# A change to a kernel

A Trainium2 kernel in raw Bass. Each change is traced through the code before it is run; then its result is given, and at the end why.

## The inputs

The reference program's inputs, by name, type and shape:

~~~text
L0_attn_x: float32 [4, 512, 512]
L0_attn_in_proj_w: float32 [2048, 512]
L0_attn_conv_w: float32 [1024, 4]
L0_attn_conv_b: float32 [1024]
L0_attn_x_proj_w: float32 [1296, 1024]
L0_attn_dt_proj_w: float32 [16, 16]
L0_attn_dt_proj_b: float32 [16]
L0_attn_A_log: float32 [16]
L0_attn_D: float32 [16]
L0_attn_out_proj_w: float32 [512, 1024]
L0_ffn_Wr: float32 [16, 512]
L0_ffn_br: float32 [16]
L0_ffn_W1: float32 [2048, 512]
L0_ffn_W2: float32 [512, 2048]
L1_attn_w_qkv: float32 [1536, 512]
L1_attn_w_proj: float32 [512, 512]
L1_attn_b_proj: float32 [512]
L1_ffn_Wg: float32 [8, 512, 512]
L1_ffn_Wu: float32 [8, 512, 512]
L1_ffn_Wd: float32 [8, 512, 512]
L1_ffn_Ga: float32 [2, 512, 64]
L1_ffn_Gb: float32 [2, 64, 512]
L1_ffn_Ua: float32 [2, 512, 64]
L1_ffn_Ub: float32 [2, 64, 512]
L1_ffn_Da: float32 [2, 512, 64]
L1_ffn_Db: float32 [2, 64, 512]
L1_ffn_Wr: float32 [512, 8]
L1_ffn_temperature: float32 [1]
~~~

## The kernel

This version passes the check below. Parts that the changes do not touch are left out, as marked.

~~~python
import math
from contextlib import ExitStack
import concourse.bass as bass
from concourse import mybir
F32 = mybir.dt.float32
F32R = mybir.dt.float32r
ALU = mybir.AluOpType
ACT = mybir.ActivationFunctionType
AX_X = mybir.AxisListType.X
P = 128
NB, SEQ, DM = 4, 512, 512
TOK = NB * SEQ
NCH = TOK // P
CPB = SEQ // P
# ... lines 15 to 19 left out
TAPS = 4
# ... lines 21 to 27 left out
    def sb(self, name, shape, dt=F32):
        return self.ctx.enter_context(self.nc.sbuf_tensor(f"{self.tag}_{name}", shape, dt))
    def ps(self, name, shape):
        return self.ctx.enter_context(self.nc.psum_tensor(f"{self.tag}_{name}", shape, F32))
    def sem(self, name):
        self.sems.append(self.nc.alloc_semaphore(f"{self.tag}_{name}"))
        return self.sems[-1]
# ... lines 35 to 41 left out
        self.eng, self.sem, self.per, self.base, self.k = eng, sem, per, 0, 0
# ... lines 43 to 60 left out
def in_proj(nc, t, ident, pre, x0, wdt, per_head):
    with ExitStack() as ctx:
        k = Kit(nc, ctx, "in")
        MT = 2 * IT
        GRP = 4
# ... lines 66 to 76 left out
        acc = k.ps("acc", [P, 4, 512])
# ... lines 78 to 195 left out
        def _(act):
# ... lines 197 to 206 left out
            def batch(b, first):
                for j in range(IT):
# ... lines 209 to 211 left out
                    nc.scalar.activation(conv[:, j % 2], acc[:, 2 * j % 4], ACT.Identity,
                                         bias=cb[:, j:j + 1], scale=cw[:, j, TAPS - 1:TAPS]).then_inc(s_c, 1)
# ... lines 214 to 221 left out
                    nc.scalar.activation(out_z[:, j % 2], acc[:, 2 * j % 4 + 1], ACT.Silu).then_inc(s_zo, 1)
# ... lines 223 to 283 left out
def inverse_deviation(nc, pool, mv, rstd, const, s_mv, s_eps, s_rstd, n):
    pool.wait_ge(s_mv, n)
    nc.gpsimd.tensor_tensor(rstd, mv[:, 1:2], const[:, 0:1], ALU.add).then_inc(s_eps, 1)
    pool.wait_ge(s_eps, n)
    nc.gpsimd.tensor_tensor(rstd, rstd, const[:, 1:2], ALU.pow).then_inc(s_rstd, 1)
# ... lines 289 to 293 left out
def ssd_phase(nc, t, ident, pre, x0, wdt, per_head):
    with ExitStack() as ctx:
# ... lines 296 to 311 left out
        rr = k.sb("rr", [P, DM])
# ... lines 313 to 333 left out
        rstd, const = k.sb("rstd", [P, 1]), k.sb("const", [P, 2])
# ... lines 335 to 345 left out
        s_const, s_tri = k.sem("constants_ready"), k.sem("triangles_ready")
# ... lines 347 to 384 left out
        def _(sp):
# ... lines 386 to 399 left out
            def step(g, slot, turn, first, left):
# ... lines 401 to 407 left out
                if not first:
                    sp.wait_ge(s_x1, g)
                    sp.dma_start(t["x1"][bass.ds(g * P - P, P), :], rr[:]).then_inc(s_out, 16)
# ... lines 411 to 415 left out
            sp.dma_start(t["x1"][TOK - P:TOK, :], rr[:]).then_inc(s_out, 16)
            sp.wait_ge(s_out, 16 * NCH)
        @block.gpsimd
        def _(pool):
            nc.gpsimd.memset(ones[:], 1.0).then_inc(s_const, 1)
            nc.gpsimd.memset(a_rep[:], 0.0).then_inc(s_const, 1)
            nc.gpsimd.memset(keep[:], 1.0).then_inc(s_const, 1)
            nc.gpsimd.memset(const[:, 0:1], EPS).then_inc(s_const, 1)
            nc.gpsimd.memset(const[:, 1:2], -0.5).then_inc(s_const, 1)
            pool.wait_ge(s_const, 3)
# ... lines 426 to 429 left out
            nc.gpsimd.memset(keep[:, CPB - 1::CPB], 0.0).then_inc(s_const, 1)
            nc.gpsimd.memset(state[:], 0.0).then_inc(s_const, 1)
            pool.wait_ge(s_const, 7)
# ... lines 433 to 469 left out
        def _(act):
# ... lines 471 to 486 left out
            def sums(c, first=False):
# ... lines 488 to 495 left out
                nc.scalar.activation(d_lhs[:], raw(c_two[:]), ACT.Identity, bias=PLUS, scale=MINUS).then_inc(s_dl, 1)
            def clamp(c, first=False):
# ... lines 498 to 502 left out
                nc.scalar.activation(decay[:].rearrange("p h l -> p (h l)"), pd[:].rearrange("p q n -> p (q n)"),
                                     ACT.Relu, scale=-1.0).then_inc(s_rel, 1)
            def decay_exp(c):
                act.wait_ge(s_rel, c + 1)
                nc.scalar.activation(decay[:], decay[:], ACT.Exp, scale=-1.0).then_inc(s_dec, 1)
# ... lines 508 to 552 left out
        def _(pe):
# ... lines 554 to 594 left out
            def step(g, slot, turn, first, left):
                if first:
                    pe.wait_ge(s_const, 7)
# ... lines 598 to 660 left out
            for kt in range(IT):
# ... lines 662 to 668 left out
                if kt == 4:
                    pe.wait_ge(s_tri, 2)
                    pe.wait_ge(s_const, 7)
# ... lines 672 to 675 left out
        def _(dve):
# ... lines 677 to 684 left out
            def masks():
# ... lines 686 to 694 left out
                dve.wait_ge(s_const, 7)
# ... lines 696 to 772 left out
            def residual_sum(g, first=False):
# ... lines 774 to 777 left out
                tt(rr[:], pc[:], res[:], ALU.add).then_inc(s_rr, 1)
# ... lines 779 to 781 left out
            def normalize(g):
                dve.wait_ge(s_rstd, g + 1)
                ts(rr[:], rr[:], mv[:, 0:1], rstd[:], ALU.subtract, ALU.mult).then_inc(s_x1, 1)
# ... lines 785 to 829 left out
def inverse_deviations(nc, pool, mv, rstd, minus_half, s_eps, s_rstd, n):
    nc.gpsimd.tensor_scalar(rstd, mv[:, :, 1], EPS, None, ALU.add).then_inc(s_eps, 1)
    pool.wait_ge(s_eps, n)
    nc.gpsimd.tensor_tensor(rstd, rstd, minus_half, ALU.pow).then_inc(s_rstd, 1)
def ffn_phase(nc, t, ident, acc, gated, w_qkv=None):
    with ExitStack() as ctx:
# ... lines 836 to 838 left out
        NE = 8 if gated else 16
# ... lines 840 to 857 left out
        GRP = CPB
        lg, pr, sel, gold = (k.sb(n, [P, GRP, NE]) for n in ("lg", "pr", "sel", "gold"))
# ... lines 860 to 862 left out
        stats, mv, rstd = k.sb("stats", [P, CPB, 6]), k.sb("mv", [P, CPB, 2]), k.sb("rstd", [P, CPB])
# ... lines 864 to 877 left out
        s_lg, s_lgc = k.sem("logits_summed"), k.sem("logits_copied")
        s_lgT, s_wts = k.sem("logits_turned"), k.sem("logits_on_tokens")
# ... lines 880 to 893 left out
        def _(sp):
# ... lines 895 to 901 left out
            if not gated:
                for c in range(CPB):
                    sp.dma_start(acc[:, c], t["x1"][c * P:(c + 1) * P, :]).then_inc(s_x0[c], 16)
            sp.dma_start(rw_raw[:], t[TAG + "router"]).then_inc(s_small, 16)
# ... lines 906 to 908 left out
            sp.dma_start(up_raw[:], t[TAG + "up"][0]).then_inc(s_lu, 16)
# ... lines 910 to 912 left out
            sp.wait_ge(s_wts, 1)
# ... lines 914 to 933 left out
            if gated:
                for ch in range(NCH):
                    sp.wait_ge(s_norm, ch + 1)
                    sp.dma_start(t["out"][ch // CPB, bass.ts(ch % CPB, P)], acc[:, ch]).then_inc(s_out, 16)
# ... lines 938 to 965 left out
        def _(act):
            def turned_logits(b):
                act.wait_ge(s_lg, b + 1)
# ... lines 969 to 1015 left out
            def router_functions(n, part):
                if not gated and part == 0:
                    act.wait_ge(s_z, n + 1)
                    nc.scalar.activation(pr[:], lg[:], ACT.Exp).then_inc(s_e, 1)
                if gated and part == 0:
                    act.wait_ge(s_z, 2 * n + 1)
                    nc.scalar.activation(pr[:], lg[:], ACT.Sigmoid).then_inc(s_e, 1)
                if gated and part == 1:
                    act.wait_ge(s_z, 2 * n + 2)
                    nc.scalar.activation(sel[:], lg[:], ACT.Exp, scale=-1 / 0.1).then_inc(s_e, 1)
                    nc.scalar.activation(pr[:], lg[:], ACT.Exp, scale=-1 / 0.3).then_inc(s_e, 1)
# ... lines 1027 to 1032 left out
        def _(pe):
            def logits(b):
                pe.wait_ge(s_rwlo, 1)
                pe.wait_ge(s_xlo, b * KT + KT)
                for kt in range(KT):
                    x = bass.ts(b, SEQ)
                    pe.matmul(pu[0:2 * NE, b], rw[:, kt], xc_hi[:, kt, x], start=kt == 0, stop=False)
                    ins = pe.matmul(pu[0:NE, b], rw[:, kt, 0:NE], xc_lo[:, kt, x], start=False, stop=kt == KT - 1)
                ins.then_inc(s_lg, 1)
# ... lines 1042 to 1062 left out
            ins.then_inc(s_wts, 1)
            def merge(e, i, before):
                if i == 0:
                    pe.wait_ge(s_lora, 64 * e + 64)
                    pe.wait_ge(s_lgc, 1)
# ... lines 1068 to 1112 left out
        def _(dve):
# ... lines 1114 to 1141 left out
            dve.wait_ge(s_wts, 1)
            parts = pd[:, 0, 0:NCH * 2 * NE].rearrange("p (c e) -> p c e", c=NCH)
            link(nc.vector.tensor_copy(wts[:], parts[:, :, 0:NE]))
            tt_(wts[:], wts[:], parts[:, :, NE:2 * NE], ALU.add).then_inc(s_lgc, 1)
            dve.wait_ge(s_lgc, 1)
# ... lines 1147 to 1155 left out
            def router_blocks(n, part):
                w = wts[:, n * GRP:(n + 1) * GRP]
                if part == 0:
                    link(tt_(w, w, rb[:].unsqueeze(1).broadcast_to([P, GRP, NE]), ALU.add))
                    link(red(sum1[:], w, AX_X, ALU.max))
                    tt_(lg[:], w, over(sum1[:], NE), ALU.subtract).then_inc(s_z, 1)
# ... lines 1162 to 1172 left out
            def router_golden(n, part):
                w = wts[:, n * GRP:(n + 1) * GRP]
                if part == 0:
                    if n == 0:
                        link(nc.vector.reciprocal(rb[:], rb[:]))
                    ts(lg[:], w, rb[:], None, ALU.mult).then_inc(s_z, 1)
                if part == 1:
# ... lines 1180 to 1185 left out
                    tt_(lg[:], lg[:], cmp1[:, :, 0], ALU.max).then_inc(s_z, 1)
# ... lines 1187 to 1192 left out
                if part == 3:
# ... lines 1194 to 1202 left out
                    link(tt_(gold[:], gold[:], over(sum2[:], NE), ALU.mult))
                    link(tt_(gold[:], gold[:], sel[:], ALU.add))
                    inverse_of_sum(gold[:])
                    for unit_, expert, size in ORDER:
                        link(tt_(w[:, :, unit_:unit_ + size], gold[:, :, expert:expert + size],
                                 over(sum1[:], size), ALU.mult))
# ... lines 1209 to 1212 left out
            def add_down(m, f, tt, u, stats_after=False):
                for c in range(CPB):
# ... lines 1215 to 1220 left out
                    stt(out=acc[:, ch], in0=pd[:, c], scalar=w, in1=acc[:, ch],
                        op0=ALU.mult, op1=ALU.add).then_inc(s_acc, 1)
                    if stats_after:
# ... lines 1224 to 1226 left out
                        nc.vector.bn_stats(stats[:, c], acc[:, ch]).then_inc(s_bn, 1)
            def finish(n, part):
                if part == 0:
# ... lines 1230 to 1232 left out
                    for c in range(CPB):
                        nc.vector.bn_stats(stats[:, c], acc[:, n * CPB + c]).then_inc(s_bn, 1)
# ... lines 1235 to 1240 left out
                if part >= 2:
                    for c in (2 * part - 4, 2 * part - 3):
                        ch = n * CPB + c
                        ts(acc[:, ch], acc[:, ch], mv[:, c, 0:1], rstd[:, c:c + 1], ALU.subtract,
# ... lines 1245 to 1289 left out
    return pe.matmul(out, ll, rh, start=False, stop=True, skip_group_check=True)
class Map:
# ... lines 1292 to 1299 stand in the diff
        k = Kit(nc, ctx, "attn")
        AH, AD = 16, 32
# ... lines 1302 to 1308 left out
        NE, R = 8, 64
        SLOTS = 2 * NE
        PC = 2 * CPB
        GOLD_C, GOLD_LO, GOLD_HI = 0.36787944117144233, 0.5 - 0.28768207245178085, 0.5
        ORDER = ((0, 2, 3), (3, 0, 2), (5, 5, 3))
        LORA = (6, 7, 8, 9)
        MERGING, TURNING, SCORING, RANKING = (5, 6, 7, 8), 10, 11, 12
# ... lines 1316 to 1323 stand in the diff
        wq_hi, wq_lo = (at_a.sb(n, [P, KT, 3 * DM], F32R) for n in ("wq_hi", "wq_lo"))
        wp_hi, wp_lo = (at_a.sb(n, [P, KT, DM], F32R) for n in ("wp_hi", "wp_lo"))
        qT = at_a.sb("qT", [P, CPB, G, P])
        ax_hi, ax_lo = (at_a.sb(n, [P, KT, P], F32R) for n in ("x_hi", "x_lo"))
        aq = at_a.sb("q", [P, DM])
        vo = at_a.sb("vo", [P, G, VW])
        kk = at_a.sb("k", [P, DM])
        o = at_a.sb("o", [P, G, HG, AD])
        o_hi, o_lo = (at_a.sb(n, [P, KT, P], F32R) for n in ("o_hi", "o_lo"))
        bd = at_a.sb("bd", [P, G, OW])
        bias = at_a.sb("bias", [P, DM])
        rr = at_a.sb("rr", [P, DM])
# ... lines 1336 to 1342 stand in the diff
        part_b = lambda m, n, i: m.sb(f"{n}{i}", [P, 2, SEQ], F32R)
        s3 = at_m.sb("s3", [P, 2, 2, P])
        for i in range(7):
            a_hi[i] = part_a(at_m, "a_hi", i)
        for i in range(7):
            b_hi[i], b_lo[i] = part_b(at_m, "b_hi", i), part_b(at_m, "b_lo", i)
        dn_lo = at_m.sb("dn_lo", [P, 2, 2, DM], F32R)
        h_hi, h_lo = (at_m.sb(n, [P, 2, 2 * SEQ], F32R) for n in ("h_hi", "h_lo"))
# ... lines 1351 to 1360 stand in the diff
        xr = at_m.sb("xr", [P, KT, 2 * SEQ])
        up_raw = at_m.sb("up_raw", [P, 2, 2, 2, KT, P])
        for i in range(7):
            a_lo[i] = part_a(at_m, "a_lo", i)
        wts = at_m.sb("wts", [P, NCH, NE])
        rw_raw = at_m.sb("rw_raw", [P, KT, NE])
# ... lines 1367 to 1373 stand in the diff
        scratch = up_raw[:, 1].rearrange("p i m k c -> p (i m k c)")
        first_cmp = [scratch[:, i * DM:(i + 1) * DM].rearrange("p (c i j) -> p c i j", c=PC, i=NE) for i in (0, 1)]
        first_log = [scratch[0:2 * NE, i * DM:(i + 1) * DM] for i in (2, 3)]
# ... lines 1377 to 1382 left out
        pt, pq, pk, pv = (k.ps(n, [P, 512]) for n in ("pt", "pq", "pk", "pv"))
        pvk, po = k.ps("pvk", [P, 2, 512]), k.ps("po", [P, 2, 512])
        X, Y, Z = (lambda i: pvk[:, i]), (lambda i: (pt, pk)[i][:]), (lambda i: po[:, i])
        ring_bank = (pv, pq)
# ... lines 1387 to 1389 left out
        s_const = k.sem("attn_constants_ready")
# ... lines 1391 to 1397 left out
        s_o, s_od = k.sem("out_summed"), k.sem("out_ready")
        s_oT, s_ohi, s_olo = k.sem("out_transposed"), k.sem("out_hi_ready"), k.sem("out_lo_ready")
# ... lines 1400 to 1405 stand in the diff
        s_ld = k.sem("down_loaded")
        s_lora = k.sem("lora_loaded")
        s_mst = k.sem("merged_stored")
        s_mem = k.sem("constants_ready")
        s_et, s_xr = k.sem("x_turned"), k.sem("x_turned_ready")
        s_lg, s_lgc, s_lgt, s_wts = (k.sem(n) for n in ("logits_summed", "logits_copied", "logits_on_tokens",
# ... lines 1412 to 1444 left out
        at = lambda n, *which: isinstance(n, int) and n in which
# ... lines 1446 to 1459 left out
        def _(sp):
            sp.dma_start(bias[:], t["proj_b"]).then_inc(s_bias, 16)
# ... lines 1462 to 1477 left out
            for n in range(2 * SLOTS):
# ... lines 1479 to 1498 left out
                if n == SLOTS + 1:
                    for ch in range(PC):
                        sp.wait_ge(s_norm, ch + 1)
                        sp.dma_start(t["out"][ch // CPB, bass.ts(ch % CPB, P)], acc[:, ch]).then_inc(s_out, 16)
            for ch in range(PC, NCH):
                sp.wait_ge(s_norm, ch + 1)
                sp.dma_start(t["out"][ch // CPB, bass.ts(ch % CPB, P)], acc[:, ch]).then_inc(s_out, 16)
            sp.wait_ge(s_out, 16 * NCH)
        @block.gpsimd
        def _(pool):
            nc.gpsimd.memset(vo[:, :, P:VW], 1.0).then_inc(s_vones, 1)
# ... lines 1510 to 1519 stand in the diff
            nc.gpsimd.memset(lower[:], 1.0).then_inc(s_mem, 1)
            pool.wait_ge(s_mem, 2)
            nc.gpsimd.affine_select(out=lower[:], in_=lower[:], compare_op=ALU.is_ge, fill=0.0, base=-1,
                                    pattern=[[1, NE], [-1, NE]], channel_multiplier=0).then_inc(s_mem, 1)
            def with_bias(n):
                pool.wait_ge(s_xT, n + 1)
# ... lines 1526 to 1531 stand in the diff
                if part == 0:
                    pool.wait_ge(s_lu[par], 16 * turn + 16)
# ... lines 1534 to 1551 left out
            def x_sums(pair, part):
                b11, b12, b21, b22 = (block_b(kh, b) for kh in range(2) for b in range(2))
                if part == 0:
                    if pair == 0:
                        pool.wait_ge(s_xr, PC)
                    pool.wait_ge(s_blo, 7 * pair + 1)
                    tt(b11, b12, b11, ALU.subtract).then_inc(s_bsum, 1)
                if part == 1:
                    pool.wait_ge(s_blo, 7 * pair + 3)
                    tt(b11, b22, b11, ALU.subtract).then_inc(s_bsum, 1)
# ... lines 1562 to 1567 stand in the diff
            def hidden_low(n, tile):
                (m, b), src = tile, {(0, 0): c_t[0][:, 0], (1, 0): c_t[1][:, 0], (1, 1): c_t[2][:, 0],
                                     (0, 1): c_last[:]}[tile]
# ... lines 1571 to 1573 left out
            def deviations(pair):
                pool.wait_ge(s_mv, PC * pair + PC)
                nc.gpsimd.tensor_scalar(rstd[:], mv[:, :, 1], EPS, None, ALU.add).then_inc(s_eps, 1)
                pool.wait_ge(s_eps, pair + 1)
                nc.gpsimd.tensor_tensor(rstd[:, 0:CPB], rstd[:, 0:CPB], minus_half[:], ALU.pow)
                nc.gpsimd.tensor_tensor(rstd[:, CPB:PC], rstd[:, CPB:PC], minus_half[:], ALU.pow).then_inc(s_rstd, 1)
            def slot(n, u, s):
# ... lines 1581 to 1587 left out
                if at(n, SLOTS - 1):
                    x_sums(1, 0)
# ... lines 1590 to 1592 left out
                if at(n, SLOTS - 1):
                    x_sums(1, 1)
# ... lines 1595 to 1600 stand in the diff
                if n >= CPB and n != NCH - 1:
                    deviation(n - CPB)
                if n == 2 * CPB - 1:
                    weight_sums(0, 0, 0, 0)
                if n == 2 * CPB:
                    weight_sums(0, 0, 0, 1)
# ... lines 1607 to 1617 stand in the diff
            hidden_low(LAST, (0, 1))
            deviations(1)
        @block.scalar
        def _(act):
            def cut_x(n):
# ... lines 1623 to 1625 left out
                nc.scalar.activation(ax_hi[:].rearrange("p k n -> p (k n)"), pt[:], ACT.Copy).then_inc(s_xhi, 1)
            def cut_out(m):
# ... lines 1628 to 1633 stand in the diff
                nc.scalar.activation(xr[:, :, bass.ts(ch, P)], pt[:].rearrange("p (k n) -> p k n", k=KT),
                                     ACT.Copy).then_inc(s_xr, 1)
            def logits_copy(b):
                rows = 2 * NE if b == 0 else NE
                act.wait_ge(s_lg, b + 1)
                nc.scalar.activation(first_log[b][0:rows], pt[0:rows], ACT.Copy).then_inc(s_lgc, 1)
            def chunk(n):
# ... lines 1641 to 1643 left out
                    act.wait_ge(s_qT, n)
                nc.scalar.activation(aq[:], pq[:], ACT.Relu).then_inc(s_qr, 1)
# ... lines 1646 to 1653 stand in the diff
                nc.scalar.activation(kk[:], pk[:], ACT.Relu).then_inc(s_kr, 1)
                act.wait_ge(s_qT, n + 1)
                if m >= 0:
                    act.wait_ge(s_o, m + 1)
                nc.scalar.activation(qT[:, n % CPB].rearrange("p g n -> p (g n)"), pq[:], ACT.Copy).then_inc(s_qTc, 1)
                if len(turns) > 1:
# ... lines 1660 to 1665 stand in the diff
                    act.wait_ge(s_w, 16)
                    nc.scalar.activation(wp_hi[:], wp_raw[:], ACT.Copy).then_inc(s_whi, 1)
# ... lines 1668 to 1683 left out
            def x_high(pair, q):
# ... lines 1685 to 1690 left out
                elif q == 0:
                    act.wait_ge(s_xr, CPB)
# ... lines 1693 to 1697 left out
                elif q == 6:
                    act.wait_ge(s_xr, PC)
# ... lines 1700 to 1724 left out
            def router_functions(pair, part):
                if part == 0:
                    act.wait_ge(s_z, 2 * pair + 1)
                    nc.scalar.activation(pr[:], lg[:], ACT.Sigmoid).then_inc(s_e, 1)
                if part == 1:
                    act.wait_ge(s_z, 2 * pair + 2)
                    nc.scalar.activation(sel[:], lg[:], ACT.Exp, scale=-1 / 0.1).then_inc(s_e, 1)
                    nc.scalar.activation(pr[:], lg[:], ACT.Exp, scale=-1 / 0.3).then_inc(s_e, 1)
# ... lines 1733 to 1736 left out
            def slot(n, u, s):
# ... lines 1738 to 1750 left out
                if at(n, SLOTS - 1):
                    x_high(1, 0)
# ... lines 1753 to 1758 stand in the diff
                    following(0, 1, 2, 3)
                if at(n, RANKING):
                    router_functions(1, 0)
# ... lines 1762 to 1775 left out
                if at(n, RANKING):
                    router_functions(1, 1)
# ... lines 1778 to 1790 left out
            for n in range(NCH):
# ... lines 1792 to 1801 left out
                    up_high(0, 0, 0, 2)
                    up_high(0, 0, 0, 3)
# ... lines 1804 to 1822 stand in the diff
        @block.tensor
        def _(pe):
            pe.sem_inc(s_oT, 1)
            pe.sem_inc(s_p, 1)
            def turn_x(n):
                if n:
                    pe.wait_ge(s_xlo, n)
                for kt in range(KT):
                    ins = pe.transpose(pt[:, bass.ts(kt, P)], acc[:, n, bass.ts(kt, P)], ident[:])
                ins.then_inc(s_xT, 1)
            def ahead_x(i):
                ch = sum(AHEAD.values(), ())[i]
                if i:
                    pe.wait_ge(s_xr, i)
                pe.wait_ge(s_ln, ch + 2)
                for kt in range(KT):
                    ins = pe.transpose(pt[:, bass.ts(kt, P)], acc[:, ch, bass.ts(kt, P)], ident[:])
                ins.then_inc(s_et, 1)
            def qkv(i, sem, cut_first):
                if cut_first:
                    pe.wait_ge(s_wlo, i + 2)
                for kt in range(KT):
                    ins = product(pe, (pq, pk, pv)[i][:], (ax_hi[:, kt], ax_lo[:, kt]),
# ... lines 1846 to 1848 left out
            def turn_q(n):
                pe.wait_ge(s_qr, n + 1)
                for g in range(G):
                    ins = pe.transpose(pq[:, bass.ts(g, P)], aq[:, bass.ts(g, P)], ident[:])
# ... lines 1853 to 1860 left out
            def attend(m):
                pe.wait_ge(s_od, m + 1)
                for g in range(G):
                    ins = pe.matmul(po[:, g // 2, (g % 2) * 256:(g % 2) * 256 + OW], qT[:, m % CPB, g], bd[:, g],
                                    start=True, stop=True)
                ins.then_inc(s_o, 1)
# ... lines 1867 to 1877 left out
            class Ring:
                def __init__(self):
                    self.base, self.off = 0, 0
                def enter(self, n):
                    self.base, self.off = ring_of(n), 0
                    self.odd = self.base % 2 if isinstance(self.base, int) else 1
# ... lines 1884 to 1887 left out
            ring = Ring()
            def up(n, q, i):
                bank, first = ((X, True), (Y, True), (X, False), (Z, True), (X, False), (Z, False), (X, False))[q]
                if i == 0:
                    pe.wait_ge(s_alo, 7 * n + q + 1)
                    if q == 1 and at(n, 0):
                        pe.wait_ge(s_lgt, 1)
                    if at(n, 0, SLOTS):
                        pe.wait_ge(s_blo, 7 * (n // SLOTS) + B_TURN[q])
                sem, count = ((s_silu, 4 * n) if i == 0 else (s_h, 4 * n), (s_c11, 2 * n - 1 + i), (s_e1, 2 * n + 1 + i),
                              (s_c21, 2 * n - 1 + i), (s_u2, 2 * n + 1 + i), (s_c22, 2 * n + 1 + i),
                              (s_u4, 2 * n + 1 + i))[q]
                reach(pe, sem, count)
                for kt in range(2):
                    ins = accumulate(pe, bank(i), (a_hi[q][:, i, kt], a_lo[q][:, i, kt]),
                                     (b_hi[q][:, kt], b_lo[q][:, kt]), first and kt == 0)
                ins.then_inc(s_up, 1)
            def down(n, par, c):
# ... lines 1906 to 1912 left out
                bank = ring.bank()
# ... lines 1914 to 1917 left out
            def merge(n, j):
                e, s = (n - LORA[0]) // 2, n % 2
                bank = ring.bank()
# ... lines 1921 to 1933 left out
            def turn(j):
                bank = ring.bank()
                if j == 0:
                    pe.wait_ge(s_ln, NCH + 1)
                for c in range(CPB):
                    ins = pe.transpose(bank[:, bass.ts(c, P)], acc[:, PC + (j // KT) * CPB + c, bass.ts(j % KT, P)], ident[:])
                ins.then_inc(s_ring, 1)
            def logits(bank, b):
                for kt in range(KT):
                    ins = pe.matmul(bank[0:NE], rw_raw[:, kt], xr[:, kt, bass.ts(b, SEQ)], start=kt == 0, stop=kt == KT - 1)
                return ins
# ... lines 1945 to 1950 left out
            def turn_logits(bank, log_t, parts=False):
                for c in range(PC):
                    w = 2 * NE if parts and c < CPB else NE
                    ins = pe.transpose(bank[:, c * 2 * NE:c * 2 * NE + w], log_t[c // CPB][0:w, bass.ts(c % CPB, P)],
                                       ident[0:w, 0:w])
                return ins
            def extras(n, c):
# ... lines 1958 to 1962 left out
                if at(n, SCORING) and c < 2:
                    if c == 0:
                        pe.wait_ge(s_free, ring_of(SCORING))
                    logits(ring.bank(), c).then_inc(s_ring, 1)
                if at(n, SCORING) and c == 2:
                    pe.wait_ge(s_free, ring_of(SCORING) + 3)
                    turn_logits(ring.bank(), log_t).then_inc(s_ring, 1)
            def slot(n, u, s):
                ring.enter(n)
                for q in range(7):
                    for i in range(2):
                        if not (at(n, 0) and (q, i) in FIRST):
                            up(n, q, i)
# ... lines 1976 to 1979 left out
            def chunk(n):
# ... lines 1981 to 1986 left out
                if m >= 0:
                    if c == 0:
                        pe.wait_ge(s_bd, b)
                    attend(m)
                    pe.wait_ge(s_olo, m + 1)
# ... lines 1992 to 2001 stand in the diff
                turn_q(n)
# ... lines 2003 to 2015 stand in the diff
                    pe.wait_ge(s_vr, n)
                qkv(2, s_v, n == 0)
# ... lines 2018 to 2020 left out
                if n < NCH - 1:
                    if turns:
# ... lines 2023 to 2028 stand in the diff
                if n == 0:
                    pe.wait_ge(s_vones, 1)
                add_vk(n, c)
                if m >= 0:
                    if n == CPB:
                        pe.wait_ge(s_wlo, 5)
                    project(m, pv)
            turn_x(0)
            for n in range(NCH):
# ... lines 2038 to 2053 stand in the diff
            ring.enter(LAST + 1)
            for c in range(PC):
                down(LAST, LAST % 2, c)
        @block.vector
        def _(dve):
            division = Chain(dve, c_div, 2)
            flat = lambda ap: ap.rearrange("p k n -> p (k n)")
            for sem in (s_od, s_olo, s_pa, s_ln):
                dve.sem_inc(sem, 1)
            def low_x(n):
                dve.wait_ge(s_xhi, n + 1)
                tt_(flat(ax_lo[:]), pt[:], raw(flat(ax_hi[:])), ALU.subtract).then_inc(s_xlo, 1)
            def norm_in(m, bank):
                dve.wait_ge(s_p, m + 1 + 1)
                dve.wait_ge(s_ln, m + 1)
                dve.wait_ge(s_xb, m + 1)
                tt_(rr[:], bank[:], acc[:, m], ALU.add).then_inc(s_pa, 1)
                dve.wait_ge(s_pa, m + 1 + 1)
                layer_norm_stats(nc, dve, rr[:], astats[:], amv[:], s_abn, s_amv, m + 1, s_bias)
            def norm_out(m):
                dve.wait_ge(s_arstd, m + 1)
                ts(acc[:, m], rr[:], amv[:, 0:1], arstd[:], ALU.subtract, ALU.mult).then_inc(s_ln, 1)
            def divide(m):
                division.round(m)
                dve.wait_ge(s_o, m + 1)
                outs = po[:].rearrange("p t (g n) -> p (t g) n", g=2)
                division.link(ts(den[:], outs[:, :, P:OW], AEPS, None, ALU.add))
                division.link(nc.vector.reciprocal(den[:], den[:]))
                dve.wait_ge(s_oT, m + 1)
                for g in range(G):
                    ins = tt_(o[:, g], outs[:, g, 0:P].rearrange("p (h d) -> p h d", h=HG),
                              den[:, g].unsqueeze(2).broadcast_to([P, HG, AD]), ALU.mult)
                ins.then_inc(s_od, 1)
            def low_out(m):
                dve.wait_ge(s_ohi, m + 1)
# ... lines 2089 to 2095 stand in the diff
                for i in range(2):
                    two = pvk[:, i].rearrange("p (g n) -> p g n", g=2)
# ... lines 2098 to 2102 left out
            def chunk(n):
                m = n - CPB
                if m >= 0:
                    divide(m)
                if n == TOKENS_AT:
# ... lines 2108 to 2113 stand in the diff
                nc.vector.tensor_copy(vo[:, :, 0:P], pv[:].rearrange("p (g n) -> p g n", g=G)).then_inc(s_vr, 1)
                if m >= 0:
                    low_out(m)
# ... lines 2117 to 2123 left out
                if m >= 0 and n < NCH - 1:
                    norm_in(m, pv)
                    norm_out(m)
# ... lines 2127 to 2130 left out
            over = lambda ap, n: ap.unsqueeze(2).broadcast_to([P, ap.shape[1], n])
# ... lines 2132 to 2136 left out
            def x_low(pair, q):
                src = {0: block_b(0, 0), 1: block_b(1, 0), 4: block_b(0, 0), 2: block_b(0, 0), 3: block_b(0, 1),
                       5: block_b(1, 0), 6: block_b(1, 1)}[q]
                dve.wait_ge(s_bhi, 7 * pair + B_TURN[q])
                tt_(b_lo[q][:], src, raw(b_hi[q][:]), ALU.subtract).then_inc(s_blo, 1)
# ... lines 2142 to 2144 left out
            class Ring:
                def __init__(self):
                    self.base, self.off = 0, 0
                def enter(self, n):
                    self.base, self.off = ring_of(n), 0
                    self.odd = self.base % 2 if isinstance(self.base, int) else 1
# ... lines 2151 to 2154 left out
            ring = Ring()
            def add_down(c, pair, w):
                bank = ring.bank()
                ch = PC * pair + c
                reach(dve, s_free, ring.base + ring.off - 8)
                stt(out=acc[:, ch], in0=bank, scalar=wts[:, ch, w] if isinstance(w, slice) else wts[:, ch, bass.ds(w, 1)],
                    in1=acc[:, ch], op0=ALU.mult, op1=ALU.add).then_inc(s_free, 1)
            def merge(n, j):
                bank = ring.bank()
# ... lines 2164 to 2174 left out
            def extras(n, c):
# ... lines 2176 to 2178 left out
                if at(n, TURNING):
                    bank = ring.bank()
                    nc.vector.tensor_copy(xr[:, c % KT, bass.ts(c // KT, SEQ)], bank).then_inc(s_free, 1)
                if at(n, SCORING) and c < 2:
                    bank = ring.bank()
                    dve.wait_ge(s_hlo, 4 * n)
                    nc.vector.tensor_copy(log_t[c][0:NE], bank[0:NE]).then_inc(s_free, 1)
                if at(n, SCORING) and c == 2:
                    bank = ring.bank()
                    nc.vector.tensor_copy(wts[:, PC:NCH], on_tokens(bank)[:, :, 0:NE]).then_inc(s_free, 1)
                    dve.wait_ge(s_free, ring.base + ring.off)
            on_tokens = lambda bank: bank[:, 0:PC * 2 * NE].rearrange("p (c e) -> p c e", c=PC)
# ... lines 2191 to 2198 left out
            def ranks(p, cmp1, cmp2):
                pj = p.unsqueeze(2).broadcast_to([P, PC, NE, NE])
                pi = p.unsqueeze(3).broadcast_to([P, PC, NE, NE])
# ... lines 2202 to 2209 left out
            def router(pair, part):
                cmp1, cmp2 = first_cmp if pair == 0 else (cmp_1, cmp_2)
                w = wts[:, pair * PC:(pair + 1) * PC]
                if part == 0:
                    if pair == 0:
                        dve.wait_ge(s_small, 32)
                        dve.wait_ge(s_mem, 3)
                        link(nc.vector.reciprocal(rb[:], rb[:]))
                    ts(lg[:], w, rb[:], None, ALU.mult).then_inc(s_z, 1)
                if part == 1:
                    dve.wait_ge(s_e, 3 * pair + 1)
                    link(ts(gold[:], pr[:], GOLD_LO, None, ALU.is_ge))
                    link(ts(flag[:], pr[:], GOLD_HI, None, ALU.is_le))
                    link(tt_(gold[:], gold[:], flag[:], ALU.mult))
                    link(ts(lg[:], pr[:], GOLD_C, None, ALU.subtract))
                    link(ts(flag[:], lg[:], -1.0, None, ALU.mult))
                    tt_(lg[:], lg[:], flag[:], ALU.max).then_inc(s_z, 1)
                if part == 2:
                    dve.wait_ge(s_e, 3 * pair + 2)
                    link(tt_(gold[:], gold[:], sel[:], ALU.mult))
                    dve.wait_ge(s_e, 3 * pair + 3)
                    ranks(pr[:], cmp1, cmp2)
                if part == 3:
                    link(red(sel[:], cmp1[:], AX_X, ALU.add))
                    ts(sel[:], sel[:], 1.5, None, ALU.is_lt).then_inc(s_router, 1)
                    dve.wait_ge(s_router, pair + 1)
                    link(tt_(sel[:], sel[:], pr[:], ALU.mult))
                    inverse_of_sum(sel[:])
                    link(tt_(sel[:], sel[:], over(sum1[:], NE), ALU.mult))
                    link(red(sum1[:], gold[:], AX_X, ALU.add))
                    link(ts(sum2[:], sum1[:], 1e-8, None, ALU.is_lt))
                    link(tt_(sel[:], sel[:], over(sum2[:], NE), ALU.mult))
                    link(ts(sum2[:], sum2[:], -1.0, 1.0, ALU.mult, ALU.add))
                    link(tt_(gold[:], gold[:], over(sum2[:], NE), ALU.mult))
                    link(tt_(gold[:], gold[:], sel[:], ALU.add))
                    inverse_of_sum(gold[:])
                    for unit_, expert, size in ORDER:
                        link(tt_(w[:, :, unit_:unit_ + size], gold[:, :, expert:expert + size],
                                 over(sum1[:], size), ALU.mult))
            def finish(pair, part):
                if part == 0 and not pair:
                    dve.wait_ge(s_free, ring_of(SLOTS + 1))
                if part in (0, 1):
                    for c in range(CPB * part, CPB * part + CPB):
                        if pair:
                            reach(dve, s_free, ring.base + c + 1)
                        nc.vector.bn_stats(stats[:, c], acc[:, PC * pair + c]).then_inc(s_bn, 1)
                if part == 2:
                    for c in range(PC):
                        dve.wait_ge(s_bn, PC * pair + c + 1)
# ... lines 2260 to 2267 left out
            def side_work(n, c):
                if at(n, RANKING):
                    if c in (0, 4, 6, 7):
                        router(1, {0: 0, 4: 1, 6: 2, 7: 3}[c])
# ... lines 2272 to 2277 left out
            def slot(n, u, s):
                more = not at(n, LAST)
                merging = at(n, *MERGING)
                ring.enter(n)
# ... lines 2282 to 2291 left out
                if at(n, SLOTS):
                    x_low(1, 5)
                    x_low(1, 6)
# ... lines 2295 to 2297 left out
                if at(n, SLOTS - 1):
                    x_low(1, 0)
# ... lines 2300 to 2303 left out
                if at(n, SLOTS - 1):
                    x_low(1, 1)
# ... lines 2306 to 2315 left out
                if at(n, SLOTS - 1):
                    x_low(1, 4)
# ... lines 2318 to 2327 left out
                if at(n, SLOTS - 1):
                    x_low(1, 2)
# ... lines 2330 to 2334 left out
                if at(n, SLOTS - 1):
                    x_low(1, 3)
# ... lines 2337 to 2346 left out
            for n in range(NCH):
# ... lines 2348 to 2353 left out
                if n == 9:
                    x_low(0, 0)
                    x_low(0, 1)
                if n == 10:
                    up_low(0, 0, 2)
                    up_low(0, 0, 3)
# ... lines 2360 to 2388 stand in the diff
                for s in range(2):
                    slot(2 * u + s, u, s)
            for n in range(2 * SLOTS - 2, 2 * SLOTS):
                slot(n, n // 2, n % 2)
            ring.enter(LAST + 1)
            for c in range(PC):
# ... lines 2395 to 2401 left out
def build(nc, t):
    with nc.sbuf_tensor("ident", [P, P], F32) as ident:
        with nc.sbuf_tensor("pre", [P, TOK * DM // P], F32) as pre, nc.sbuf_tensor("x0", [P, 2, IT, P], F32R) as x0, \
                nc.sbuf_tensor("wdt", [NH, DI + NH], F32) as wdt, nc.sbuf_tensor("heads", [P, 3, NH], F32) as per_head:
            in_proj(nc, t, ident, pre, x0, wdt, per_head)
            ssd_phase(nc, t, ident, pre, x0, wdt, per_head)
        with nc.sbuf_tensor("acc", [P, NCH, DM], F32) as acc:
            with nc.sbuf_tensor("w_qkv", [P, KT, 3 * DM], F32) as w_qkv:
                ffn_phase(nc, t, ident, acc, gated=False, w_qkv=w_qkv)
                attn_experts(nc, t, ident, acc, w_qkv)
def lay_out(inp):
    import numpy as np
    def cm(w):
        return w.T.reshape(w.shape[1] // P, P, w.shape[0]).transpose(1, 0, 2)
    def rows(v):
        return np.broadcast_to(v, (P, v.shape[0]))
    def up_tiles(w):
        u, n = w.shape[:2]
        return w.reshape(u, n, KT, P, 4, P).transpose(0, 3, 1, 4, 2, 5)
    def down_tiles(w):
        return w.reshape(w.shape[0], 4, P, DM).transpose(0, 2, 1, 3)
# ... lines 2423 to 2457 left out
def kernel(**inputs):
# ... lines 2459 to 2462 left out
    t = {n: nc.dram_tensor(f"in_{n}", v.shape, F32, kind="ExternalInput").ap() for n, v in laid.items()}
    for n, shape in (("xh", (IT, P, TOK)), ("xl", (IT, P, TOK)), ("zs", (IT, P, TOK)), ("x1", (TOK, DM)),
                     ("e_up_m", (4, P, 2, 2, KT, P)), ("e_dn_m", (4, P, 2, DM))):
        t[n] = nc.dram_tensor(n, shape, F32, kind="Internal").ap()
# ... lines 2467 to 2470 left out
~~~

## The check

Each version is built for the chip and then run in the instruction-level simulator with its race detector on. The run must end, and the outputs must be finite and agree with the reference within bounds. A version can fail by a data race, a semaphore race, a deadlock, NaN or inf, wrong values, a read of memory that it has not written, or a refusal by the build. The simulator fills memory that was never written with NaN and refuses most reads of bytes that still belong to an earlier tile.

## Change 1, to the kernel above

~~~diff
--- before.py
+++ after.py
@@ -1292,8 +1292,10 @@
     def __init__(self, nc, tag, pos):
         self.nc, self.tag, self.pos = nc, tag, pos
     def sb(self, name, shape, dt=F32):
-        offset = self.pos
-        self.pos += (4 * math.prod(shape[1:]) + 31) // 32 * 32
+        size = 4 * math.prod(shape[1:])
+        line = 128 if size >= 2048 else 32
+        offset = (self.pos + line - 1) // line * line
+        self.pos = offset + size
         return self.nc.alloc_sbuf_tensor_at(f"{self.tag}_{name}", shape, dt, offset=offset)
 def attn_experts(nc, t, ident, acc, w_qkv):
     with ExitStack() as ctx:
@@ -1316,8 +1318,9 @@
         B_TURN = {0: 1, 1: 2, 4: 3, 2: 4, 3: 5, 5: 6, 6: 7}
         H_TURN = {(0, 0): 1, (1, 0): 2, (1, 1): 3, (0, 1): 4}
         FIRST = ((0, 0), (0, 1), (1, 0))
+        TAIL = NCH - CPB
         AHEAD = {8: (0, 1), 9: (2, 3), 10: (4, 5), 11: (6,), 12: (7,)}
-        PARTS_AT, PLAIN_AT, TOKENS_AT = 12, 13, 13
+        PARTS_AT, PLAIN_AT, TOKENS_AT = 11, 12, 13
         w_pos = nc.sbuf_base - 4 * KT * 3 * DM
         at_a = Map(nc, "attn", nc.sbuf_base)
         wp_raw = at_a.sb("wp_raw", [P, KT, DM])
@@ -1336,7 +1339,7 @@
         same = at_a.sb("same", [P, HG, AD])
         den = at_a.sb("den", [P, G, HG])
         astats, amv = at_a.sb("stats", [P, 6]), at_a.sb("mv", [P, 2])
-        arstd, const = at_a.sb("rstd", [P, 1]), at_a.sb("const", [P, 2])
+        arstd, shift, const = at_a.sb("rstd", [P, 1]), at_a.sb("shift", [P, 1]), at_a.sb("const", [P, 3])
         at_m = Map(nc, "moe", w_pos)
         a_hi, a_lo, b_hi, b_lo = [None] * 7, [None] * 7, [None] * 7, [None] * 7
         part_a = lambda m, n, i: m.sb(f"{n}{i}", [P, 2, 2, P], F32R)
@@ -1351,10 +1354,10 @@
         dn_hi = at_m.sb("dn_hi", [P, 2, 2, DM], F32R)
         dn_raw = at_m.sb("dn_raw", [P, 2, DM])
         c_t = [at_m.sb("c_t0", [P, 2, SEQ])]
-        at_m.pos += 32
+        at_m.pos += 128
         c_t += [at_m.sb(f"c_t{i}", [P, 2, SEQ]) for i in (1, 2)]
         c_last = at_m.sb("c_last", [P, SEQ])
-        at_m.pos += 64
+        at_m.pos += 128
         cmp_1, cmp_2 = (at_m.sb(n, [P, PC, NE, NE]) for n in ("cmp1", "cmp2"))
         stats, mv, rstd = at_m.sb("stats", [P, PC, 6]), at_m.sb("mv", [P, PC, 2]), at_m.sb("rstd", [P, PC])
         at_m = Map(nc, "moe", at_a.pos)
@@ -1367,7 +1370,8 @@
         rw = at_m.sb("rw", [P, KT, 2 * NE], F32R)
         rb = at_m.sb("rb", [P, 1])
         lower = at_m.sb("lower", [P, NE, NE])
-        lg, pr, sel, gold, flag = (at_m.sb(n, [P, PC, NE]) for n in ("lg", "pr", "sel", "gold", "flag"))
+        lg, pr, sel, gold = (at_m.sb(n, [P, PC, NE]) for n in ("lg", "pr", "sel", "gold"))
+        flag = sel
         sum1, sum2 = at_m.sb("sum1", [P, PC]), at_m.sb("sum2", [P, PC])
         minus_half = at_m.sb("minus_half", [P, CPB])
         assert at_m.pos <= nc.sbuf_top, at_m.pos - nc.sbuf_top
@@ -1400,6 +1404,7 @@
         s_p, s_pa = k.sem("projected"), k.sem("residual_added")
         s_abn, s_amv, s_aeps, s_arstd, s_ln = (k.sem(n) for n in ("attn_bn_stats_ready", "attn_mv_ready", "attn_eps_added",
                                                                  "attn_rstd_ready", "attn_normalized"))
+        s_shift = k.sem("attn_shift_ready")
         c_div = k.sem("dve_division_steps")
         s_small = k.sem("router_loaded")
         s_lu = [k.sem(f"up_loaded{i}") for i in range(2)]
@@ -1510,10 +1515,11 @@
             nc.gpsimd.memset(const[:, 0:1], EPS).then_inc(s_const, 1)
             nc.gpsimd.memset(const[:, 1:2], -0.5).then_inc(s_const, 1)
             nc.gpsimd.memset(same[:], 1.0).then_inc(s_const, 1)
-            pool.wait_ge(s_const, 3)
+            nc.gpsimd.memset(const[:, 2:3], -1.0).then_inc(s_const, 1)
+            pool.wait_ge(s_const, 4)
             nc.gpsimd.affine_select(out=same[:], in_=same[:], compare_op=ALU.is_ge, fill=0.0, base=0,
                                     pattern=[[-AD, HG], [0, AD]], channel_multiplier=1).then_inc(s_const, 1)
-            pool.wait_ge(s_const, 4)
+            pool.wait_ge(s_const, 5)
             nc.gpsimd.affine_select(out=same[:], in_=same[:], compare_op=ALU.is_ge, fill=0.0, base=AD - 1,
                                     pattern=[[AD, HG], [0, AD]], channel_multiplier=-1).then_inc(s_const, 1)
             nc.gpsimd.memset(minus_half[:], -0.5).then_inc(s_mem, 1)
@@ -1526,6 +1532,11 @@
                 nc.gpsimd.tensor_tensor(acc[:, n], acc[:, n], bias[:], ALU.add).then_inc(s_xb, 1)
             def deviation(m):
                 inverse_deviation(nc, pool, amv[:], arstd[:], const[:], s_amv, s_aeps, s_arstd, m + 1)
+                if m >= TAIL - 1:
+                    nc.gpsimd.tensor_tensor(shift[:], amv[:, 0:1], const[:, 2:3], ALU.mult).then_inc(s_shift, 1)
+                    pool.wait_ge(s_shift, 2 * (m - TAIL + 1) + 1)
+                    pool.wait_ge(s_arstd, m + 1)
+                    nc.gpsimd.tensor_tensor(shift[:], shift[:], arstd[:], ALU.mult).then_inc(s_shift, 1)
             tt = nc.gpsimd.tensor_tensor
             def weight_sums(n, par, turn, part):
                 a11, a12, a21, a22 = (block_a(par, m, kh) for m in range(2) for kh in range(2))
@@ -1562,6 +1573,7 @@
                 if part == 2:
                     pool.wait_ge(s_lg, 2)
                     tt(b12, b22, b12, ALU.subtract).then_inc(s_bsum, 1)
+                if part == 3:
                     pool.wait_ge(s_blo, 7 * pair + 2)
                     pool.wait_ge(s_bsum, 4 * pair + 2)
                     tt(b21, b21, b11, ALU.subtract).then_inc(s_bsum, 1)
@@ -1595,6 +1607,7 @@
                 hidden_low(n, (1, 0))
                 if at(n, SLOTS - 1):
                     x_sums(1, 2)
+                    x_sums(1, 3)
             pool.wait_ge(s_bias, 16)
             for n in range(NCH):
                 with_bias(n)
@@ -1607,11 +1620,12 @@
                     weight_sums(0, 0, 0, 2)
                 if n == PLAIN_AT:
                     x_sums(0, 0)
-            deviation(NCH - CPB - 1)
             x_sums(0, 1)
-            deviation(NCH - CPB)
+            deviation(TAIL - 1)
             x_sums(0, 2)
-            for m in range(NCH - CPB + 1, NCH):
+            deviation(TAIL)
+            x_sums(0, 3)
+            for m in range(TAIL + 1, NCH):
                 deviation(m)
             slots(pool, slot)
             hidden_low(LAST, (1, 1))
@@ -1628,6 +1642,9 @@
                 act.wait_ge(s_oT, m + 1 + 1)
                 act.wait_ge(s_p, m + 1)
                 nc.scalar.activation(o_hi[:].rearrange("p k n -> p (k n)"), pk[:], ACT.Copy).then_inc(s_ohi, 1)
+            def norm_out(m):
+                act.wait_ge(s_shift, 2 * (m - TAIL + 1) + 2)
+                nc.scalar.activation(acc[:, m], rr[:], ACT.Identity, bias=shift[:], scale=arstd[:]).then_inc(s_ln, 1)
             def ahead_x(i):
                 ch = sum(AHEAD.values(), ())[i]
                 act.wait_ge(s_et, i + 1)
@@ -1646,8 +1663,6 @@
                 turns = AHEAD.get(n, ())
                 if turns:
                     ahead_x(turns[0])
-                if n == PLAIN_AT:
-                    logits_copy(1)
                 act.wait_ge(s_k, n + 1)
                 if n:
                     act.wait_ge(s_vk, n)
@@ -1660,6 +1675,12 @@
                     ahead_x(turns[1])
                 if n == PARTS_AT:
                     logits_copy(0)
+                if n == PLAIN_AT:
+                    logits_copy(1)
+                if n == TOKENS_AT:
+                    router_functions(0, 0)
+                if n == TOKENS_AT + 1:
+                    router_functions(0, 1)
                 if m >= 0:
                     cut_out(m)
                 if n == 0:
@@ -1753,6 +1774,8 @@
                 silu(n, s_c11, 0)
                 take(n, 0, 2, s_u2, 1, 2)
                 take(n, 1, 2, s_u2, 1, 2)
+                if at(n, 0):
+                    norm_out(NCH - 1)
                 if at(n, SLOTS - 1):
                     x_high(1, 1)
                 if plain:
@@ -1804,19 +1827,19 @@
                 if n == 11:
                     up_high(0, 0, 0, 4)
                     up_high(0, 0, 0, 5)
-                if n == 13:
-                    router_functions(0, 0)
-                if n == 14:
-                    router_functions(0, 1)
-            cut_out(NCH - 4)
             x_high(0, 4)
-            cut_out(NCH - 3)
+            cut_out(TAIL)
+            cut_out(TAIL + 1)
+            norm_out(TAIL - 1)
             x_high(0, 2)
-            cut_out(NCH - 2)
+            cut_out(TAIL + 2)
+            norm_out(TAIL)
             x_high(0, 3)
-            cut_out(NCH - 1)
+            cut_out(TAIL + 3)
+            norm_out(TAIL + 1)
             x_high(0, 5)
             x_high(0, 6)
+            norm_out(TAIL + 2)
             slots(act, slot)
             hidden_high(LAST, (1, 1), used_by(LAST, 7))
             hidden_high(LAST, (0, 1), used_by(LAST, 7))
@@ -1992,10 +2015,9 @@
                 turns = AHEAD.get(n, ())
                 if turns:
                     ahead_x(turns[0])
-                if n == PLAIN_AT:
-                    pe.wait_ge(s_lgc, 1)
-                    pe.wait_ge(s_xr, PC)
-                    logits(pt[:], 1).then_inc(s_lg, 1)
+                if n == TOKENS_AT:
+                    pe.wait_ge(s_lgc, 2)
+                    turn_logits(pt[:], first_log, True).then_inc(s_wts, 1)
                 if n:
                     pe.wait_ge(s_kr, n)
                 qkv(1, s_k, n == 0)
@@ -2003,13 +2025,13 @@
                 if len(turns) > 1:
                     ahead_x(turns[1])
                 if n == PARTS_AT:
-                    pe.wait_ge(s_xr, PC)
+                    pe.wait_ge(s_xr, turns[-1] + 1)
                     pe.wait_ge(s_rwlo, 1)
                     pe.wait_ge(s_blo, 2)
                     logits_of_parts(pt[:]).then_inc(s_lg, 1)
-                if n == TOKENS_AT:
-                    pe.wait_ge(s_lgc, 2)
-                    turn_logits(pt[:], first_log, True).then_inc(s_wts, 1)
+                if n == PLAIN_AT:
+                    pe.wait_ge(s_xr, PC)
+                    logits(pt[:], 1).then_inc(s_lg, 1)
                 if m >= 0:
                     pe.wait_ge(s_pa, m + 1)
                 if n:
@@ -2023,6 +2045,8 @@
                         pe.wait_ge(s_xr, turns[-1] + 1)
                     if n == PARTS_AT:
                         pe.wait_ge(s_lgc, 1)
+                    if n == PLAIN_AT:
+                        pe.wait_ge(s_lgc, 2)
                     if n == TOKENS_AT:
                         pe.wait_ge(s_lgt, 1)
                     turn_x(n + 1)
@@ -2038,16 +2062,16 @@
                 chunk(n)
             pe.wait_ge(s_bd, NB)
             pe.wait_ge(s_qTc, NCH)
-            attend(NCH - CPB)
+            ring.enter(0)
+            attend(TAIL)
             for c in range(CPB):
-                m = NCH - CPB + c
+                m = TAIL + c
+                if c < len(FIRST):
+                    up(0, *FIRST[c])
                 pe.wait_ge(s_olo, m + 1)
                 turn_out(m)
                 if c < CPB - 1:
                     attend(m + 1)
-                if c:
-                    ring.enter(0)
-                    up(0, *FIRST[c - 1])
                 pe.wait_ge(s_pa, m if c else m + 1)
                 project(m, (pv, pq)[c % 2])
             slots(pe, slot)
@@ -2089,7 +2113,7 @@
                 tt_(flat(o_lo[:]), pk[:], raw(flat(o_hi[:])), ALU.subtract).then_inc(s_olo, 1)
             def mask_vk(b):
                 if b == 0:
-                    dve.wait_ge(s_const, 5)
+                    dve.wait_ge(s_const, 6)
                 dve.wait_ge(s_vk, CPB * b + CPB)
                 if b:
                     dve.wait_ge(s_o, CPB * b)
@@ -2108,6 +2132,10 @@
                     dve.wait_ge(s_wts, 1)
                     link(nc.vector.tensor_copy(wts[:, 0:PC], on_tokens(pt[:])[:, :, 0:NE]))
                     tt_(wts[:, 0:CPB], wts[:, 0:CPB], on_tokens(pt[:])[:, 0:CPB, NE:2 * NE], ALU.add).then_inc(s_lgt, 1)
+                    dve.wait_ge(s_lgt, 1)
+                    router(0, 0)
+                if n == TOKENS_AT + 2:
+                    router(0, 3)
                 dve.wait_ge(s_v, n + 1)
                 if n:
                     dve.wait_ge(s_vk, n)
@@ -2360,29 +2388,28 @@
                 if n == 11:
                     up_low(0, 0, 4)
                     up_low(0, 0, 5)
-                if n == 13:
-                    dve.wait_ge(s_lgt, 1)
-                    router(0, 0)
-                if n == 14:
+                if n == TOKENS_AT:
                     router(0, 1)
-                if n == 15:
+                if n == TOKENS_AT + 1:
                     router(0, 2)
-            for c in range(CPB):
-                m = NCH - CPB + c
-                divide(m)
-                if c:
-                    norm_out(m - 2)
-                low_out(m)
-                norm_in(m - 1, (pv, pq)[(c - 1) % 2] if c else pv)
-                if c == 0:
-                    router(0, 3)
-                if c < 3:
-                    x_low(0, (4, 2, 3)[c])
-            norm_out(NCH - 2)
+            divide(TAIL)
+            x_low(0, 4)
+            low_out(TAIL)
+            divide(TAIL + 1)
+            norm_in(TAIL - 1, pv)
+            low_out(TAIL + 1)
+            divide(TAIL + 2)
+            norm_in(TAIL, pv)
+            x_low(0, 2)
+            low_out(TAIL + 2)
+            divide(TAIL + 3)
+            norm_in(TAIL + 1, pq)
+            x_low(0, 3)
+            low_out(TAIL + 3)
+            norm_in(TAIL + 2, pv)
             x_low(0, 5)
-            norm_in(NCH - 1, (pv, pq)[(CPB - 1) % 2])
             x_low(0, 6)
-            norm_out(NCH - 1)
+            norm_in(TAIL + 3, pq)
             for n in range(SLOTS + 2):
                 slot(n, n // 2, n % 2)
             with dve.Fori(NE + 1, 2 * NE - 1) as u:
~~~

### Trace

1. Hunks in order.
- `Map.sb` aligns buffers of 2048 B or more to 128 B, others to 32 B.
- `TAIL` = 12. `PARTS_AT, PLAIN_AT` go from 12, 13 to 11, 12.
- `shift` [P,1] is new and `const` becomes [P,3].
- The pads 32 and 64 become 128 each. `flag` becomes `sel`. `s_shift` is new.
- `s_const` counts rise by one.
- Pool `deviation` makes `shift` for m >= 11. `x_sums` part 2 is split in two.
- ACT gets `norm_out` for chunks 11 to 15, writing `acc`. Router and logit copies move.
- PE: logits and turned logits on `pt` move, and the `FIRST` ups start one trip earlier.
- DVE: router(0,·) moves, and the tail is written out.

2. Space, in bytes. Sizes come from the shapes; taking VW so that vo, rounded up to 32, is 2080 fits the old pad of 32 (VW itself is not printed). Relative to w_pos, at_a runs wp_raw 24576, wq 32768, wp_hi/lo 81920, qT 98304, ax 106496, aq 110592, vo from 112640, kk 114816, o 116864, o_hi/o_lo 118912, bd 123008..125120, bias 125184, rr 127232..129280, same to 129792, den to 129856, stats to 129880, mv 129888, arstd 129920, shift 129952, const 129984..129996. With ident 512 and acc 32768 below w_pos, the end is 163276. Then xr is at 163328 and ends at 179712, up_raw 196096, a_lo 210432, wts 210944, rw_raw 211072, rw 211328, rb 211332, lower 211360..211616, four router tiles 212640, sums 212704, minus_half 212720. The old sum is 212768 by the same method. The new end is lower and under the limit of about 208 KiB.

3. Do the overlays still line up? The moe map has s3 and a_hi to 16384, b pairs to 73728, dn_lo 81920, h 98304, dn_hi 106496, dn_raw 110592, c_t0 114688, pad to 114816, c_t1 118912, c_t2 123008, c_last 125056, pad to 125184, cmp_1 127232, cmp_2 129280, stats to 129472, mv 129536, rstd 129568. Each lands on the same attention tile as before. rr lies only under cmp_2, and arstd and shift lie under nothing in this map.

4. That matters for `norm_out(NCH - 1)` inside ACT slot 0. Could slot work overwrite rr first? pair 0 uses `first_cmp`, and cmp_2 is first written in slot SCORING = 11, through `log_t`, long after. finish's stats cover `same` only.

5. `shift` and `arstd` reuse. deviation(11): s_amv >= 12, pow gives s_arstd 12, the first mult gives s_shift 1, the wait is 2*0+1 = 1, the second mult gives 2. ACT waits 2*0+2 = 2. For m = 15: waits 9, then ACT waits 10. Can deviation(12) overwrite shift while ACT reads it? It waits s_amv 13, from norm_in(12), which has `dve.wait_ge(s_ln, m + 1)` = 13. s_ln is seeded 1, so 13 means norm_out(11) completed. The same wait guards rr and amv. DVE raises s_ln to 12 with norm_out(10) and ACT's first increment hangs on norm_in(11), so the two producers are ordered.

6. Constants: four memsets, `wait_ge(s_const, 4)`, an affine_select makes 5, the second makes 6, DVE waits 6. `const[:, 2:3]` is covered by the first wait. The activation takes SBUF [P,1] bias and scale; rr*arstd - mean*arstd is the same function. Legal.

7. Logits. n = 11: PE ahead_x(6), then `wait_ge(s_xr, turns[-1] + 1)` = 7, so ACT has emptied pt; parts need s_blo 2 (DVE after chunk 9) and s_rwlo, whose producer is left out. s_lg 1, logits_copy(0), s_lgc 1, and turn_x(12) waits for it. n = 12: ahead_x(7) needs s_ln 9, which norm_out(7) gives in chunk 11; logits wait s_xr 8, s_lg 2, s_lgc 2, and turn_x(13) waits 2. n = 13: turn_logits early, DVE waits s_wts, s_lgt 1, turn_x(14) waits it. Pool's x_sums(0,0) at 12 writes block (0,0), not the second half that `logits(pt, 1)` reads; part 2 still waits s_lg 2.

8. Router. DVE chunk 13 makes s_z 1 with no ACT result needed inside; ACT chunk 13 waits it before cut_out(9). router(0,1) follows chunk 13 with s_e 1 and gives s_z 2; ACT chunk 14 waits 2. router(0,2) follows with s_e 2 and 3. router(0,3) is in chunk 15. No cycle appears. Is `flag = sel` safe? The last printed flag read is `tt_(lg[:], lg[:], flag[:], ALU.max).then_inc(s_z, 1)`, and ACT writes sel only after that count. The body of `ranks` is partly left out.

9. x_high(0,4) now precedes cut_out(12). b_hi[4] is 49152..53248, over wq_hi's kt 2 v part, so chunk 15's qkv(2) must have finished. ACT has by then run cut_out(11), `wait_ge(s_oT, m + 1 + 1)` = 13, and turn_out(11) on PE. Its line in chunk is left out; lines 2018 to 2020, after `qkv(2, ...)`, are the gap where it can stand, since pk must first yield k. The Trainium skill (TensorE: Matmul & The Clock Gate) says matmuls complete in program order, so that wait would cover qkv(2). This is the least visible link.

10. Tail run by hand. DVE divide(12), x_low(0,4) on ACT's x_high, low_out(12). PE turn_out(12), attend(13). divide(13) has s_o 14 and s_oT 14. norm_in(11) has s_p 13, s_ln 12, giving s_pa 13, so project(12) goes. low_out(13) needs cut_out(13): s_oT 15 and s_p 14, both reached. divide(14); norm_in(12) needs s_ln 13 from ACT after cut_out(13); Pool x_sums(0,1) had s_blo 3, then deviation(11) had s_amv 12. x_low(0,2) follows ACT x_high(0,2). low_out(14) needs cut_out(14): s_oT 16, s_p 15. norm_in(13) needs norm_out(12), after Pool part 2 and deviation(12). low_out(15): s_oT 17, s_p 16 from project(14) on s_pa 14. norm_in(14) needs norm_out(13); x_low 5 and 6 need part 3, already run. norm_in(15) needs s_p 17 (s_pa 15) and norm_out(14). It drains.

11. PSUM. up(0,0,0) at c = 0 writes pvk[:,0]; `pe.wait_ge(s_bd, NB)` precedes, so mask_vk is done. up(0,1,0) writes pt after `wait_ge(s_lgt, 1)`. pv and pq alternate: m = 14 on pv waits s_pa 14, norm_in(12); m = 15 on pq waits 15, norm_in(13). These match the DVE bank arguments pv, pq, pv, pq for 12 to 15.

12. acc chunk 15 is now written by ACT in slot 0. Pair 0 touches chunks 0 to 7; `turn` waits s_ln 17, which norm_out(15) reaches. DVE's pair 1 adds come later through that chain.

13. Weighing: no printed line fails. The riskiest new access is ACT's read of rr, shift and arstd across engines, closed by norm_in's s_ln wait and the overlay map. Remaining doubt sits in step 9's unseen line and in s_rwlo. The forecast is a pass.

Verdict before the run: it passes the check (chance of passing: 82 in 100).

### Result

The version passed the check. It also gave the right result on a Trainium2 chip.

## Why change 1 passed

A near version failed with a data race:

~~~text
PsumBankConflict: PSUM bank conflict (core 0): Activation READ(attn_pt) and the earlier PE WRITE(attn_pt) both use PSUM bank 0, partitions 0-31, and nothing orders them: the earlier instruction is PE instruction #5381 and engine Activation is only synchronized with PE instructions through #5362.
Prior Instruction I-11156 :  PE Matmult out=[dt.float32@attn_pt_set:[[512, 16], [1, 512]]] in=[dt.float32r@moe_b_hi0_7565_set+512:[[1024, 128], [1, 512]], dt.float32r@moe_rw_7604_set+16:[[64, 128], [1, 16]]] start_tensor_calc=False stop_tensor_calc=False tile_size=(128, 32) tile_position=(0, 0) 
[cut]
~~~

From that version to this one:

~~~diff
--- before.py
+++ after.py
@@ -2026,5 +2026,5 @@
                     ahead_x(turns[1])
                 if n == PARTS_AT:
-                    pe.wait_ge(s_xr, turns[-1])
+                    pe.wait_ge(s_xr, turns[-1] + 1)
                     pe.wait_ge(s_rwlo, 1)
                     pe.wait_ge(s_blo, 2)
~~~

The easiest place to break was bank `pt` in PE chunk 11. The change moves `PARTS_AT` from 12 to 11, where `AHEAD[11]` is `(6,)`. The old `pe.wait_ge(s_xr, PC)` no longer fits there: count 8 comes from the copy of x 7, whose transposes PE issues only in chunk 12.

PE's `ahead_x(6)` fills `pt`, and ACT copies it to `xr` and raises `s_xr` to 7. `logits_of_parts(pt[:])` then overwrites `pt`. `pe.wait_ge(s_xr, turns[-1] + 1)` waits for 7, so the copy is complete.

The near version waited for 6, which the previous copy already gives. `turn_q(11)` waits `s_qr` 12, but ACT issues that Relu before the `ahead_x` copy. `pe.wait_ge(s_kr, n)` covers only chunk 10's `kk`. Neither orders the copy of x 6.

The message fits: the PE write has 16 output rows of 512 with operands `moe_b_hi0` and `moe_rw`, so it is a parts-logits matmul. The Activation read of `attn_pt` is likely the copy of x 6, since its instruction is not printed.

The message gives the rule applied, two engines on one PSUM bank and partitions with no order. The PSUM skill page says such an overlap on trn2 raises `PSUM_COLLISION` and can return wrong data.

The trace in hindsight. The forecast was right. Step 7 decided it: it read the wait as `turns[-1] + 1` = 7, "so ACT has emptied pt", which is the value the near version lacked. The final step nevertheless ranked the `rr`, `shift` and `arstd` reads as riskiest; that chain does hold, through `norm_in`'s `s_ln` wait.

Step 9 is false in "over wq_hi's kt 2 v part": 49152..53248 holds that part only to 51200, and the rest is the first 2048 bytes of kt 3. Those bytes too must be free before `x_high(0, 4)`.

Step 2 guessed VW. Step 9 rested on the unprinted `turn_out` call, step 7 on the unprinted producer of `s_rwlo`, and step 8 on part of `ranks`. The pass shows no fault at any of them in the run made.

To carry over. When work on a shared PSUM bank moves to an earlier loop trip, recompute from that trip's own index the count that says the bank's last reader is done: copy i is complete at i + 1.
